# A change to a kernel

A Trainium2 kernel in Tile for eight cores. Each change is traced through the code before it is run; then its result is given, and at the end why.

## The inputs

From the reference program:

~~~python
kernel_name = 'mk_vit_tower_d1_tok_img1024_r4_26cbeb'
~~~

The reference program's inputs, by name, type and shape, before any split over the cores:

~~~text
x: bfloat16 [32, 3, 112, 112]
L0_tok_W: bfloat16 [256, 768]
L0_tok_b: bfloat16 [256]
L0_attn_w_attn: bfloat16 [256, 768]
L0_attn_w_proj: bfloat16 [256, 256]
L0_attn_lambda_q1: bfloat16 [8]
L0_attn_lambda_q2: bfloat16 [8]
L0_attn_lambda_k1: bfloat16 [8]
L0_attn_lambda_k2: bfloat16 [8]
L0_attn_gamma: bfloat16 [16]
L0_ffn_Wg: bfloat16 [16, 256]
L0_ffn_We_gate: bfloat16 [16, 128, 256]
L0_ffn_We_up: bfloat16 [16, 128, 256]
L0_ffn_We_down: bfloat16 [16, 256, 128]
L0_ffn_Ws_gate: bfloat16 [512, 256]
L0_ffn_Ws_up: bfloat16 [512, 256]
L0_ffn_Ws_down: bfloat16 [256, 512]
L0_ffn_Wsg: bfloat16 [1, 256]
~~~

## The kernel

This version passes the check below.

~~~python
import ml_dtypes
import numpy as np
import concourse.bass as bass
import concourse.tile as tile
from concourse import mybir
from concourse.kernels.custom_comms.mesh import tile_mesh_allgather_device
F32 = mybir.dt.float32
I32 = mybir.dt.int32
BF = mybir.dt.bfloat16
ACT = mybir.ActivationFunctionType
ALU = mybir.AluOpType
AX = mybir.AxisListType
PS = bass.MemoryType.PSUM
NEG = -1.0e30
LN_EPS = 1e-5
def input_shard_spec():
    return {"x": (("core_a", "core_b", "hbm"), None, None, None)}
def _tables():
    idn = np.eye(128, dtype=np.float32)
    hm = np.zeros((128, 4), np.float32)
    for p in range(128):
        hm[p, (p % 32) // 8] = 0.125
    i2 = np.zeros((128, 128), np.float32)
    mask_s = np.zeros((128, 49), np.float32)
    mask_t = np.zeros((128, 49), np.float32)
    negi = np.zeros((128, 98), np.float32)
    for h in (0, 64):
        for t in range(49):
            i2[h + t, t] = 1.0
            i2[h + t, 64 + t] = 1.0
            mask_s[h + t, t + 1:] = NEG
            mask_t[h + t, :t] = NEG
    for i in range(2):
        for t in range(49):
            negi[64 * i + t, 49 * i + t] = -1.0
    esel = np.zeros((128, 8, 49), np.float32)
    for r in range(4):
        for cj in range(8):
            esel[32 * r + cj, cj, :] = 1.0
    ta = np.concatenate([idn, hm], axis=1)
    tb = np.concatenate([i2, mask_s, mask_t, negi, esel.reshape(128, -1)], axis=1)
    return ta.astype(ml_dtypes.bfloat16), tb.astype(ml_dtypes.bfloat16)
RSEED = float(0x5F3759DF - (1 << 22))
def kernel(tc, ins, outs):
    nc = tc.nc
    out = outs[0]
    tab_a, tab_b = _tables()
    ta_d = nc.inline_tensor(tab_a, "tab_a")
    tb_d = nc.inline_tensor(tab_b, "tab_b")
    nosync = mybir.DependencyInfo(mybir.DependencyClass.NoSync, mybir.DependencyReason.DATA)
    with (
        tc.tile_pool(name="const", bufs=1) as cp,
        tc.tile_pool(name="wk", bufs=1) as wk,
        tc.tile_pool(name="rot", bufs=2) as rot,
        tc.tile_pool(name="hps", bufs=1, space=PS) as hps,
        tc.tile_pool(name="sps", bufs=2, space=PS) as sps,
        tc.tile_pool(name="bps", bufs=2, space=PS) as bps,
    ):
        def big(name, dt=F32):
            n = 512 if dt == F32 else 1024
            return bps.tile([128, 2, n], dt, name=name, tag="big")
        def sm(name):
            return sps.tile([128, 512], F32, name=name, tag="sm")
        xin = cp.tile([84, 1792], BF, name="xin")
        xsrc = ins["x"].rearrange("b c (g y) w -> (b c g) (y w)", g=7)
        nc.sync.dma_start(out=xin[:, 0:896], in_=xsrc[:, 0:896])
        nc.sync.dma_start(out=xin[:, 896:1792], in_=xsrc[:, 896:1792])
        ta = cp.tile([128, 132], BF, name="ta")
        nc.scalar.dma_start(out=ta[:], in_=ta_d[:, :])
        idb = ta[:, 0:128]
        wt = cp.tile([128, 6, 256], BF, name="wt")
        nc.sync.dma_start_transpose(out=wt[:], in_=ins["L0_tok_W"][:, :])
        brow = cp.tile([1, 256], BF, name="brow")
        nc.scalar.dma_start(out=brow[:], in_=ins["L0_tok_b"][:].rearrange("(o d) -> o d", o=1))
        wqkv = cp.tile([128, 2, 768], BF, name="wqkv")
        nc.scalar.dma_start(out=wqkv[:], in_=ins["L0_attn_w_attn"].rearrange("(k p) n -> p k n", p=128))
        lv = cp.tile([128, 4, 8], BF, name="lv")
        for i, k in enumerate(("lambda_q1", "lambda_q2", "lambda_k1", "lambda_k2")):
            nc.gpsimd.dma_start(out=lv[:, i, :], in_=ins["L0_attn_" + k][:].rearrange("(o d) -> o d", o=1).to_broadcast([128, 8]))
        tb = cp.tile([128, tab_b.shape[1]], BF, name="tb")
        nc.gpsimd.dma_start(out=tb[:], in_=tb_d[:, :])
        i2 = tb[:, 0:128]
        mask_s = tb[:, 128:177]
        mask_t = tb[:, 177:226]
        negi = tb[:, 226:324]
        esel = tb[:, 324:716].rearrange("p (c m) -> p c m", c=8)
        wproj = cp.tile([128, 2, 256], BF, name="wproj")
        wpv = ins["L0_attn_w_proj"].rearrange("(c r q) n -> c q r n", c=2, r=2)
        for c in range(2):
            nc.gpsimd.dma_start(out=wproj[64 * c:64 * c + 64], in_=wpv[c])
        gam = cp.tile([128, 1], BF, name="gam")
        with nc.allow_non_contiguous_dma(reason="16-value gamma and 256-value gate row"):
            nc.gpsimd.dma_start(out=gam[:, :], in_=ins["L0_attn_gamma"][:].rearrange("(o d u) -> o d u", o=1, u=1).to_broadcast([8, 16, 1]))
            wgt = cp.tile([128, 2, 32], BF, name="wgt")
            nc.gpsimd.dma_start(out=wgt[:, :, 16:17], in_=ins["L0_ffn_Wsg"].rearrange("o (k p) -> p k o", p=128))
        NE = 20
        wg = cp.tile([128, 2, NE * 128], BF, name="wg")
        wu = cp.tile([128, 2, NE * 128], BF, name="wu")
        wd = cp.tile([128, NE, 256], BF, name="wd")
        nc.sync.dma_start_transpose(out=wgt[:, :, 0:16], in_=ins["L0_ffn_Wg"][:, :])
        nc.sync.dma_start_transpose(out=wg[:, :, 2048:2560], in_=ins["L0_ffn_Ws_gate"][:, :])
        nc.sync.dma_start_transpose(out=wu[:, :, 2048:2560], in_=ins["L0_ffn_Ws_up"][:, :])
        nc.sync.dma_start_transpose(out=wd[:, 16:20, :], in_=ins["L0_ffn_Ws_down"][:, :])
        for q in range(4):
            e0 = 4 * q
            nc.sync.dma_start_transpose(out=wg[:, :, 512 * q:512 * q + 512], in_=ins["L0_ffn_We_gate"][e0:e0 + 4].rearrange("e h d -> (e h) d"))
            nc.sync.dma_start_transpose(out=wu[:, :, 512 * q:512 * q + 512], in_=ins["L0_ffn_We_up"][e0:e0 + 4].rearrange("e h d -> (e h) d"))
            nc.sync.dma_start_transpose(out=wd[:, e0:e0 + 4, :].rearrange("p e d -> p (e d)"), in_=ins["L0_ffn_We_down"][e0:e0 + 4].rearrange("e d h -> (e d) h"))
        nc.scalar.preload_act_table_set("natural_log_exp_and_others")
        warm = cp.tile([128, 512], BF, name="warm")
        nc.vector.memset(warm[:], 0.0)
        ones = cp.tile([1, 128], BF, name="ones")
        nc.vector.memset(ones[:], 1.0)
        epsb = cp.tile([128, 1], F32, name="epsb")
        nc.vector.memset(epsb[:, 0:1], LN_EPS)
        xh = wk.tile([128, 2, 4, 64], BF, name="xh")
        xl = wk.tile([128, 2, 4, 64], BF, name="xl")
        nc.gpsimd.memset(xh[:], 0.0)
        nc.gpsimd.memset(xl[:], 0.0)
        vaug = wk.tile([128, 2, 16, 32], F32, name="vaug")
        nc.gpsimd.memset(vaug[:], 0.0)
        nc.gpsimd.memset(vaug[:, :, :, 16:17], 1.0)
        msb = [wk.tile([128, 2, 32], BF, name=f"msb{u}") for u in range(4)]
        for m in msb:
            nc.gpsimd.memset(m[:], 0.0)
        sqs = [wk.tile([98, 8, 17], F32, name=f"sq{u}") for u in range(4)]
        for q_ in sqs:
            nc.gpsimd.memset(q_[:, :, 16:17], 8.0e-5)
        nwarm = [0]
        def warm_hb(n):
            for _ in range(n):
                nc.tensor.matmul(hb[1][:, 256:512], warm[:, 0:128], warm[:, 0:256], start=False, stop=True, skip_group_check=True)
        def keep_warm(n, dst=None):
            if dst is None:
                nwarm[0] += 1
                dst = big(f"wps{nwarm[0]}")[:, 0, :]
            for _ in range(n):
                nc.tensor.matmul(dst, warm[:, 0:128], warm[:, 0:dst.shape[-1]], start=True, stop=True, skip_group_check=True)
        with tc.manual_schedule(engines={mybir.EngineType.PE}):
            keep_warm(6)
            xps = [sps.tile([128, 1024], BF, name=f"xps{h}", tag="sm") for h in range(2)]
            xr = wk.tile([84, 7, 16, 16], BF, name="xr")
            xiv = xin[:].rearrange("p (y g w) -> p g y w", y=16, g=7)
            for h in range(2):
                xl_ = nc.vector.tensor_copy(xr[:, :, 8 * h:8 * h + 8, :], xiv[:, :, 8 * h:8 * h + 8, :])
            for h in range(2):
                for gx in range(7):
                    src = xr[:, gx, 8 * h:8 * h + 8, :].rearrange("p y w -> p (y w)")
                    nc.tensor.transpose(xps[h][:, 84 * gx:84 * gx + 84], src, idb[0:84, 0:84])
            keep_warm(2)
            pat = wk.tile([128, 2, 3, 4, 49], BF, name="pat")
            for p in range(2):
                for h in range(2):
                    for b in (2 * p, 2 * p + 1):
                        src = xps[h][:, 0:588].rearrange("p (x b c g) -> p b c g x", x=7, b=4, c=3)[:, b]
                        dst = pat[:, h, :, b].rearrange("p c (g x) -> p c g x", g=7)
                        if h == 0:
                            pc_ = nc.vector.tensor_copy(dst, src)
                        else:
                            nc.scalar.copy(dst, src)
            idf = cp.tile([128, 128], F32, name="idf")
            ic = nc.vector.tensor_copy(idf[:], idb)
            hmask = cp.tile([128, 4], F32, name="hmask")
            hc = nc.vector.tensor_copy(hmask[:], ta[:, 128:132])
            for x_ in (ic, hc):
                tc.add_manual_dep(x_.ins, pc_.ins.name, nosync, reason="after patches")
            hb = [hps.tile([128, 512], F32, name=f"hb{p}") for p in range(2)]
            for p in range(2):
                for h in range(2):
                    for c in range(3):
                        nc.tensor.matmul(hb[p][0:98, 0:256], pat[:, h, c, 2 * p:2 * p + 2, :].rearrange("q b t -> q (b t)"), wt[:, 2 * c + h, :],
                                         start=(h == 0 and c == 0), stop=False, skip_group_check=True)
                nc.tensor.matmul(hb[p][0:98, 0:256], ones[:, 0:98], brow[:], start=False, stop=True, skip_group_check=True)
            keep_warm(3)
        def rsqrt_col(v, scale, bias, nm):
            n = v.shape[0]
            hv = rot.tile([n, 1], F32, name=f"hv{nm}")
            nc.vector.tensor_scalar(hv[:], v, 0.5 * scale, 0.5 * bias, op0=ALU.mult, op1=ALU.add)
            y = rot.tile([n, 3], F32, name=f"ry{nm}")
            b = rot.tile([n, 2], F32, name=f"rb{nm}")
            nc.vector.tensor_scalar(y[:, 0:1].bitcast(I32), hv[:].bitcast(I32), -0.5, RSEED, op0=ALU.mult, op1=ALU.add)
            for i in range(2):
                yi = y[:, i:i + 1]
                nc.vector.tensor_scalar(b[:, i:i + 1], yi, yi, hv[:], op0=ALU.mult, op1=ALU.mult)
                nc.vector.scalar_tensor_tensor(y[:, i + 1:i + 2], b[:, i:i + 1], 1.5, yi, op0=ALU.subtract, op1=ALU.mult)
            return y[:, 2:3]
        exps = []
        lns = {}
        def ln_stats(nm, p, on_act):
            st = rot.tile([98, 6], F32, name=f"st{nm}{p}")
            nc.vector.bn_stats(st[:], hb[p][0:98, 0:256])
            mv = rot.tile([98, 2], F32, name=f"mv{nm}{p}")
            nc.vector.bn_aggr(mv[:], st[:])
            if on_act:
                lv_ = rot.tile([98, 2], F32, name=f"lv{nm}{p}")
                nc.scalar.activation(lv_[:, 0:1], mv[:, 1:2], ACT.Ln, bias=epsb[0:98, 0:1])
                exps.append(nc.scalar.activation(lv_[:, 1:2], lv_[:, 0:1], ACT.Exp, scale=-0.5))
                rs = lv_[:, 1:2]
            else:
                rs = rsqrt_col(mv[:, 1:2], 1.0, LN_EPS, f"{nm}{p}")
            lns[nm, p] = (mv, rs)
        def ln_apply(nm, p):
            mv, rs = lns[nm, p]
            xn = wk.tile([98, 256], F32, name=f"xn{nm}{p}")
            for k in range(2):
                nc.vector.tensor_scalar(xn[:, 128 * k:128 * k + 128], hb[p][0:98, 128 * k:128 * k + 128], mv[:, 0:1], rs, op0=ALU.subtract, op1=ALU.mult)
            return xn
        kt = [wk.tile([128, 2, 98], F32, name=f"kt{p}") for p in range(2)]
        qsb = [wk.tile([128, 2, 98], F32, name=f"qsb{p}") for p in range(2)]
        qbd = [wk.tile([128, 2, 4, 98], F32, name=f"qbd{p}") for p in range(2)]
        qks, vpss = [None] * 2, [None] * 2
        def ln_t(p, wu_):
            xn = ln_apply("a", p)
            xt = sm(f"xt{p}")
            keep_warm(wu_, xt[:])
            for k in range(2):
                nc.tensor.transpose(xt[:, 98 * k:98 * k + 98], xn[:, 128 * k:128 * k + 128], idf[0:98, 0:98])
            sv = xt[:, 0:196].rearrange("q (k i t) -> q k i t", k=2, i=2)
            hv = xh[:, :, 2 * p:2 * p + 2, 0:49]
            nc.scalar.copy(hv, sv)
            nc.vector.tensor_tensor(xl[:, :, 2 * p:2 * p + 2, 0:49], sv, hv, op=ALU.subtract)
        def qk_mm(p, lo, wu_=0):
            if not lo:
                qks[p] = sm(f"qk{p}")
                keep_warm(wu_, qks[p][:])
            qkv = qks[p][:, 0:392].rearrange("q (z c t) -> q z c t", z=2, c=2)
            src = xl if lo else xh
            for z in (0, 1):
                for c in range(2):
                    for k in range(2):
                        nc.tensor.matmul(qkv[:, z, c], wqkv[:, k, 256 * z + 128 * c:256 * z + 128 * c + 128],
                                         src[:, k, 2 * p:2 * p + 2, 0:49], start=(not lo and k == 0 and z == 0 and c == 0), stop=lo, skip_group_check=True)
            if lo:
                nc.scalar.copy(qsb[p][:], qkv[:, 0])
                nc.scalar.copy(kt[p][:], qkv[:, 1])
                for j in range(4):
                    if j != 2:
                        nc.vector.tensor_scalar(qbd[p][:, :, j, :], qsb[p][:], hmask[:, j:j + 1], None, op0=ALU.mult)
                    else:
                        nc.scalar.mul(qbd[p][:, :, j, :], qsb[p][:], hmask[:, j:j + 1])
        def v_mm(p, lo, wu_=0):
            if not lo:
                vpss[p] = sm(f"vps{p}")
                keep_warm(wu_, vpss[p][:])
            src = xl if lo else xh
            for k in range(2):
                nc.tensor.matmul(vpss[p][:, 0:256], src[:, k, 2 * p:2 * p + 2, :].rearrange("q i t -> q (i t)"),
                                 wqkv[:, k, 512:768], start=(not lo and k == 0), stop=lo, skip_group_check=True)
            if lo:
                nc.scalar.copy(vaug[:, p, :, 0:16], vpss[p][:, 0:256].rearrange("q (n d) -> q n d", d=16))
        nlam = cp.tile([128, 1], F32, name="nlam")
        gam4 = cp.tile([128, 1], F32, name="gam4")
        def consts(after):
            lp = cp.tile([128, 2, 8], F32, name="lp")
            a = nc.vector.tensor_tensor(lp[:], lv[:, 0:2, :], lv[:, 2:4, :], op=ALU.mult)
            g = nc.vector.tensor_scalar(gam4[:], gam[:], 3.2, None, op0=ALU.mult)
            for x in (a, g):
                tc.add_manual_dep(x.ins, after.ins.name, nosync, reason="late constants")
            ls = cp.tile([128, 2], F32, name="ls")
            nc.vector.tensor_reduce(ls[:], lp[:], axis=AX.X, op=ALU.add)
            le = cp.tile([128, 2], F32, name="le")
            exps.append(nc.scalar.activation(le[:], ls[:], ACT.Exp))
            nc.vector.tensor_scalar(nlam[:], le[:, 1:2], le[:, 0:1], 0.2, op0=ALU.subtract, op1=ALU.subtract)
        sts, pts, opss, o2s, maxs = {}, {}, {}, {}, {}
        def mask_mm(dst, mask):
            for rl in range(2):
                nc.tensor.matmul(dst[:, rl, 0:392], i2[64 * rl:64 * rl + 49, :],
                                 mask[64 * rl:64 * rl + 49, :].unsqueeze(1).to_broadcast([49, 8, 49]),
                                 start=True, stop=False, skip_group_check=True)
        def scores(us, ut):
            if us is not None:
                sb = big(f"sb{us}")
                mask_mm(sb, mask_s)
            if ut is not None:
                st = sts[ut] = big(f"st{ut}")
                mask_mm(st, mask_t)
            for c in range(2):
                if ut is not None:
                    p, rr = divmod(ut, 2)
                    for i in range(2):
                        for rl in range(2):
                            r = 2 * rr + rl
                            tok = slice(49 * i, 49 * i + 49)
                            nc.tensor.matmul(st[64 * i:64 * i + 49, rl, 196 * c:196 * c + 196],
                                             kt[p][32 * r:32 * r + 32, c, tok], qbd[p][32 * r:32 * r + 32, c, :, tok],
                                             start=False, stop=False, skip_group_check=True)
                if us is not None:
                    p, rr = divmod(us, 2)
                    for j in range(4):
                        for i in range(2):
                            for rl in range(2):
                                r = 2 * rr + rl
                                tok = slice(49 * i, 49 * i + 49)
                                cj = 4 * c + j
                                nc.tensor.matmul(sb[64 * i:64 * i + 49, rl, 49 * cj:49 * cj + 49],
                                                 qbd[p][32 * r:32 * r + 32, c, j, tok], kt[p][32 * r:32 * r + 32, c, tok],
                                                 start=False, stop=True, skip_group_check=True)
            if us is not None:
                maxs[us] = nc.vector.tensor_reduce(msb[us][:, :, 0:8], sb[:, :, 0:392].rearrange("p r (h s) -> p r h s", h=8),
                                                   axis=AX.X, op=ALU.max)
        mtss = {}
        def neg_max(u):
            rr = u % 2
            st = sts[u]
            for rl in range(2):
                r = 2 * rr + rl
                nc.tensor.matmul(st[32 * r:32 * r + 32, 0, 392:490], msb[u][:, rl, :], negi, start=False, stop=True, skip_group_check=True)
            mts = mtss[u] = rot.tile([128, 98], BF, name=f"mts{u}", tag="mts")
            nc.scalar.copy(mts[64 * rr:64 * rr + 64, :], st[64 * rr:64 * rr + 64, 0, 392:490])
        def softmax_t(u):
            rr = u % 2
            st, mts = sts[u], mtss[u]
            for cj in range(8):
                for i in range(2):
                    for rl in range(2):
                        r = 2 * rr + rl
                        nc.tensor.matmul(st[64 * i:64 * i + 49, rl, 49 * cj:49 * cj + 49],
                                         esel[32 * r:32 * r + 32, cj, :], mts[32 * r:32 * r + 32, 49 * i:49 * i + 49],
                                         start=False, stop=True, skip_group_check=True)
            pt = wk.tile([128, 2, 8, 49], F32, name=f"pt{u}")
            exps.append(nc.scalar.activation(pt[:].rearrange("p r h t -> p r (h t)"), st[:, :, 0:392], ACT.Exp))
            pts[u] = pt
        ots = {}
        def pv(u, warmups=0):
            p, rr = divmod(u, 2)
            pt = pts[u]
            if u >= 2:
                ob = big(f"ops{u}")
                ops = [ob[:, i, :] for i in range(2)]
            else:
                ops = [sm(f"ops{u}{i}")[:] for i in range(2)]
            keep_warm(warmups, ops[0])
            for rl in range(2):
                r = 2 * rr + rl
                for c in range(2):
                    for jj in range(2):
                        for i in range(2):
                            qd = 2 * c + jj
                            nc.tensor.matmul(ops[i][32 * qd:32 * qd + 32, 98 * rl:98 * rl + 98],
                                             vaug[64 * i:64 * i + 49, p, 8 * c + 2 * r + jj, :],
                                             pt[64 * i:64 * i + 49, rl, 4 * c + 2 * jj:4 * c + 2 * jj + 2, :],
                                             start=True, stop=True)
            ot = ots[u] = wk.tile([128, 4, 2, 49], F32, name=f"ot{u}")
            for i in range(2):
                otc = nc.scalar.copy(ot[:, :, i, :], ops[i][:, 0:196].rearrange("q (m t) -> q m t", m=4))
            if u == 3:
                exps.append(otc)
        pst = {}
        def post_a(u):
            ot = ots[u]
            tps = sm(f"tps{u}")
            tq = tps[0:98, :].rearrange("t (a c r q) -> t a r c q", a=2, c=2, r=2)
            for rl in range(2):
                for a in range(2):
                    nc.tensor.transpose(tq[:, a, rl], ot[:, 2 * rl + a].rearrange("q i t -> q (i t)"), idf[:])
            tv = tps[0:98, :].rearrange("t (a n d) -> t a n d", a=2, n=8, d=32)
            rc = rot.tile([98, 2, 8], F32, name=f"rc{u}")
            nc.vector.reciprocal(rc[:], tv[:, :, :, 16])
            aa = rot.tile([98, 2, 8, 16], F32, name=f"aa{u}")
            nc.vector.tensor_tensor(aa[:], tv[:, :, :, 0:16], rc[:].unsqueeze(3).to_broadcast([98, 2, 8, 16]), op=ALU.mult)
            oo = rot.tile([98, 8, 16], F32, name=f"oo{u}")
            nc.vector.scalar_tensor_tensor(oo[:], aa[:, 1], nlam[0:98], aa[:, 0], op0=ALU.mult, op1=ALU.add)
            sq = sqs[u]
            nc.vector.scalar_tensor_tensor(sq[:, :, 0:16], oo[:], 0.5, oo[:], op0=ALU.mult, op1=ALU.mult)
            hv = rot.tile([98, 8], F32, name=f"rh{u}")
            nc.vector.tensor_reduce(hv[:], sq[:], axis=AX.X, op=ALU.add)
            pst[u] = (oo, hv)
        def post_b(u, on_act):
            oo, hv = pst[u]
            y = rot.tile([98, 3, 8], F32, name=f"yy{u}")
            if on_act:
                nc.scalar.activation(y[:, 0], hv[:], ACT.Ln, scale=2.0)
                exps.append(nc.scalar.activation(y[:, 2], y[:, 0], ACT.Exp, scale=-0.5))
            else:
                g = rot.tile([98, 2, 8], F32, name=f"yg{u}")
                b = rot.tile([98, 2, 8], F32, name=f"yb{u}")
                nc.vector.tensor_scalar(y[:, 0].bitcast(I32), hv[:].bitcast(I32), -0.5, RSEED, op0=ALU.mult, op1=ALU.add)
                nc.vector.tensor_tensor(g[:, 0], hv[:], y[:, 0], op=ALU.mult)
                nc.vector.tensor_tensor(b[:, 0], g[:, 0], y[:, 0], op=ALU.mult)
                nc.vector.scalar_tensor_tensor(y[:, 1], b[:, 0], 1.5, y[:, 0], op0=ALU.subtract, op1=ALU.mult)
                nc.vector.scalar_tensor_tensor(g[:, 1], b[:, 0], 1.5, g[:, 0], op0=ALU.subtract, op1=ALU.mult)
                nc.vector.tensor_tensor(b[:, 1], g[:, 1], y[:, 1], op=ALU.mult)
                nc.vector.scalar_tensor_tensor(y[:, 2], b[:, 1], 1.5, y[:, 1], op0=ALU.subtract, op1=ALU.mult)
            o2 = o2s[u] = rot.tile([98, 8, 16], F32, name=f"o2{u}")
            nc.vector.tensor_tensor(o2[:], oo[:], y[:, 2].unsqueeze(2).to_broadcast([98, 8, 16]), op=ALU.mult)
        xos = {}
        def proj_t(u):
            op_ = sm(f"op{u}")
            nc.tensor.transpose(op_[:, 0:98], o2s[u][:].rearrange("t n d -> t (n d)"), idf[0:98, 0:98])
            xoh = rot.tile([128, 98], BF, name=f"xoh{u}")
            xol = rot.tile([128, 98], BF, name=f"xol{u}")
            nc.scalar.mul(xoh[:], op_[:, 0:98], gam4[:])
            nc.vector.scalar_tensor_tensor(xol[:], op_[:, 0:98], gam4[:], xoh[:], op0=ALU.mult, op1=ALU.subtract)
            xos[u] = (xoh, xol)
        def proj(u):
            p, rr = divmod(u, 2)
            for src in xos[u]:
                nc.tensor.matmul(hb[p][0:98, 0:256], src[:], wproj[:, rr, :], start=False, stop=True, skip_group_check=True)
        xb = [wk.tile([128, 2, 98], BF, name=f"xb{p}") for p in range(2)]
        xbl = [wk.tile([128, 2, 98], BF, name=f"xbl{p}") for p in range(2)]
        wr = [wk.tile([98, 17], BF, name=f"wr{p}") for p in range(2)]
        silus = []
        x2s, lgs = {}, {}
        xms = {}
        def ln2_n(p, on_act):
            ln_stats("b", p, on_act)
            xms[p] = ln_apply("b", p)
        def ln2_t(p):
            xm = xms[p]
            x2 = sm(f"x2{p}")
            for k in range(2):
                nc.tensor.transpose(x2[:, 98 * k:98 * k + 98], xm[:, 128 * k:128 * k + 128], idf[0:98, 0:98])
            sv = x2[:, 0:196].rearrange("q (k t) -> q k t", k=2)
            if p == 0:
                nc.vector.tensor_copy(xb[p][:], sv)
            else:
                nc.scalar.copy(xb[p][:], sv)
            nc.vector.tensor_tensor(xbl[p][:], sv, xb[p][:], op=ALU.subtract)
        def router(p):
            lg = sm(f"lg{p}")
            n = 0
            for src in (xb[p], xbl[p]):
                for k in range(2):
                    nc.tensor.matmul(lg[0:98, 0:17], src[:, k, :], wgt[:, k, 0:17], start=(n == 0), stop=(n == 3))
                    n += 1
            ll = rot.tile([98, 16], F32, name=f"ll{p}")
            nc.vector.tensor_copy(ll[:], lg[0:98, 0:16])
            t8 = rot.tile([98, 8], F32, name=f"t8{p}")
            nc.vector.max(t8[:], ll[:])
            th = rot.tile([98, 2], F32, name=f"th{p}")
            nc.vector.tensor_tensor(th[:, 0:1], t8[:, 0:1], t8[:, 1:2], op=ALU.subtract)
            nc.vector.tensor_copy(th[:, 1:2], lg[0:98, 16:17])
            tt = rot.tile([98, 2], F32, name=f"tt{p}")
            silus.append(nc.scalar.activation(tt[:], th[:], ACT.Tanh, scale=0.5))
            w2 = rot.tile([98, 1], F32, name=f"w2{p}")
            nc.vector.tensor_scalar(w2[:], tt[:, 0:1], -0.5, 0.5, op0=ALU.mult, op1=ALU.add)
            nc.vector.tensor_scalar(wr[p][:, 16:17], tt[:, 1:2], 0.5, 0.5, op0=ALU.mult, op1=ALU.add)
            nc.vector.memset(t8[:, 2:8], 3.0e38)
            ml = rot.tile([98, 16], F32, name=f"ml{p}")
            nc.vector.match_replace(out=ml[:], in_to_replace=t8[:], in_values=ll[:], imm_value=-3.0e38)
            sel = rot.tile([98, 16], F32, name=f"sel{p}")
            nc.vector.tensor_tensor(sel[:], ml[:], ll[:], op=ALU.not_equal)
            eq = rot.tile([98, 16], F32, name=f"eq{p}")
            nc.vector.tensor_scalar(eq[:], ll[:], t8[:, 0:1], tt[:, 0:1], op0=ALU.is_equal, op1=ALU.mult)
            nc.vector.scalar_tensor_tensor(wr[p][:, 0:16], eq[:], w2[:], sel[:], op0=ALU.add, op1=ALU.mult)
        every = wk.tile([98, 2, 8, 256], BF, name="every")
        hus = {}
        def moe_up(p, g):
            gu = big(f"gu{p}{g}")
            for z, w in ((0, wg), (1, wu)):
                for e in range(4):
                    m = 4 * g + e
                    for k in range(2):
                        nc.tensor.matmul(gu[:, z, 98 * e:98 * e + 98], w[:, k, 128 * m:128 * m + 128], xb[p][:, k, :],
                                         start=(k == 0), stop=(k == 1), skip_group_check=True)
            sg = rot.tile([128, 392], BF, name=f"sg{p}{g}", tag="sg")
            silus.append(nc.scalar.activation(sg[:], gu[:, 0, 0:392], ACT.Silu))
            if p == 0:
                us = rot.tile([128, 392], BF, name=f"us{p}{g}", tag="us")
                nc.scalar.copy(us[:], gu[:, 1, 0:392])
                hu = hus[p, g] = wk.tile([128, 392], BF, name=f"hu{p}{g}")
                nc.vector.tensor_tensor(hu[:], sg[:], us[:], op=ALU.mult)
            else:
                hu = hus[p, g] = wk.tile([128, 392], F32, name=f"hu{p}{g}")
                nc.vector.tensor_tensor(hu[:], sg[:], gu[:, 1, 0:392], op=ALU.mult)
        hhs = {}
        def moe_w(p, g):
            wbp = sm(f"wb{p}{g}")
            for e in range(1 if g == 4 else 4):
                m = 4 * g + e
                nc.tensor.matmul(wbp[:, 98 * e:98 * e + 98], wr[p][:, m:m + 1].to_broadcast([98, 128]),
                                 idb[0:98, 0:98], start=True, stop=True, skip_group_check=True)
            hh = hhs[p, g] = rot.tile([128, 4, 98], BF, name=f"hh{p}{g}", tag="hh")
            huv = hus[p, g][:].rearrange("p (e t) -> p e t", e=4)
            ne = 1 if g == 4 else 4
            wsrc = wbp[:, 0:98 * ne].rearrange("p (e t) -> p e t", e=ne)
            if p == 0:
                ws = rot.tile([128, ne, 98], BF, name=f"ws{p}{g}", tag=f"ws{ne}")
                nc.scalar.copy(ws[:], wsrc)
                wsrc = ws[:]
            if g == 4:
                wsrc = wsrc.to_broadcast([128, 4, 98])
            (nc.gpsimd if p == 0 else nc.vector).tensor_tensor(hh[:], huv, wsrc, op=ALU.mult)
        def moe_down(p, g):
            for e in range(4):
                nc.tensor.matmul(hb[p][0:98, 0:256], hhs[p, g][:, e, :], wd[:, 4 * g + e, :],
                                 start=False, stop=True, skip_group_check=True)
        def gather(p):
            mine = wk.tile([98, 256], BF, name=f"mine{p}")
            nc.scalar.copy(mine[:], hb[p][0:98, 0:256])
            ev = every[:, p]
            tile_mesh_allgather_device(tc, ev, mine[:], "R p f -> S p R f", replica_groups=[list(range(8))])
            ov = out.rearrange("(r p i) t d -> p (i t) r d", r=8, p=2)[p]
            nc.sync.dma_start(out=ov, in_=ev)
        with tc.manual_schedule(engines={mybir.EngineType.PE, mybir.EngineType.Activation}):
            ln_stats("a", 0, True)
            ln_stats("a", 1, True)
            ln_t(0, 0)
            qk_mm(0, False, 2)
            qk_mm(0, True)
            ln_t(1, 2)
            v_mm(0, False, 1)
            scores(0, None)
            qk_mm(1, False)
            qk_mm(1, True)
            v_mm(0, True)
            v_mm(1, False, 1)
            v_mm(1, True)
            consts(maxs[0])
            scores(1, 0)
            neg_max(0)
            warm_hb(3)
            softmax_t(0)
            warm_hb(6)
            scores(2, 1)
            neg_max(1)
            pv(0)
            softmax_t(1)
            warm_hb(4)
            post_a(0)
            scores(3, 2)
            neg_max(2)
            pv(1)
            softmax_t(2)
            warm_hb(4)
            post_b(0, True)
            proj_t(0)
            post_a(1)
            warm_hb(2)
            scores(None, 3)
            neg_max(3)
            warm_hb(2)
            pv(2)
            softmax_t(3)
            proj(0)
            warm_hb(2)
            post_b(1, True)
            post_a(2)
            proj_t(1)
            pv(3)
            warm_hb(4)
            proj(1)
            post_b(2, True)
            ln2_n(0, True)
            warm_hb(2)
            post_a(3)
            warm_hb(8)
            proj_t(2)
            warm_hb(2)
            ln2_t(0)
            with tc.high_priority(offset=2000):
                post_b(3, False)
            warm_hb(3)
            proj(2)
            warm_hb(2)
        with tc.manual_schedule(engines={mybir.EngineType.PE}):
            router(0)
            moe_up(0, 4)
            with tc.high_priority(offset=2000):
                proj_t(3)
            moe_up(0, 0)
            with tc.high_priority(offset=2000):
                proj(3)
                ln2_n(1, False)
            moe_up(0, 1)
            moe_up(0, 2)
            moe_w(0, 4)
            moe_w(0, 0)
            with tc.high_priority(offset=2000):
                ln2_t(1)
            moe_up(0, 3)
            moe_down(0, 4)
            router(1)
            moe_w(0, 1)
            moe_down(0, 0)
            moe_up(1, 4)
            moe_w(0, 2)
            moe_down(0, 1)
            moe_up(1, 0)
            moe_w(0, 3)
            moe_down(0, 2)
            moe_up(1, 1)
            moe_down(0, 3)
            gather(0)
            moe_w(1, 4)
            moe_up(1, 2)
            moe_w(1, 0)
            moe_down(1, 4)
            moe_up(1, 3)
            moe_w(1, 1)
            moe_down(1, 0)
            moe_w(1, 2)
            moe_down(1, 1)
            moe_w(1, 3)
            moe_down(1, 2)
            moe_down(1, 3)
            gather(1)
        pre = nc.scalar.preload_act_table_set("silu_and_others")
        for x in exps:
            tc.add_manual_dep(pre.ins, x.ins.name, nosync, reason="table order")
        for x in silus:
            tc.add_manual_dep(x.ins, pre.ins.name, nosync, reason="table order")
~~~

## The check

Each version is built for the chip and then run in the instruction-level simulator with its race detector on. The run must end, and the outputs must be finite and agree with the reference within bounds. A version can fail by a data race, a semaphore race, a deadlock, NaN or inf, wrong values, a read of memory that it has not written, or a refusal by the build. The simulator fills memory that was never written with NaN and refuses most reads of bytes that still belong to an earlier tile. Tile gives a tile its slot at its first write; tiles of one tag take their slots in the order in which the code first writes them, while other ready work may be reordered; a deadlock over slots is found when the kernel is built. The race detector takes semaphore waits and drains, with what follows from them, as order. Queue order serves between TensorE's matmuls and transposes, except in the row-tile case below; on another engine it does not order a compute instruction's write after an earlier compute instruction's read, whatever the distance. It also counts as data races, when nothing orders them, two engines on one PSUM bank and 32-partition quadrant, reads included; two matmuls from different row tiles of one tiling mode into one bank and quadrant; and two Pool instructions in which different Q7 cores both read or both write the same 16 partitions, the cores being counted from each operand's start partition. A wait on an engine's compute instruction covers its earlier compute instructions. Most reads of SBUF or PSUM bytes last written under another tensor's name are refused, padding included.

## Change 1, to the kernel above

~~~diff
--- before.py
+++ after.py
@@ -22,23 +22,23 @@
         hm[p, (p % 32) // 8] = 0.125
     i2 = np.zeros((128, 128), np.float32)
     mask_s = np.zeros((128, 49), np.float32)
-    mask_t = np.zeros((128, 49), np.float32)
     negi = np.zeros((128, 98), np.float32)
+    mcols = np.zeros((128, 56), np.float32)
+    esel = np.zeros((128, 8, 64), np.float32)
     for h in (0, 64):
         for t in range(49):
             i2[h + t, t] = 1.0
             i2[h + t, 64 + t] = 1.0
             mask_s[h + t, t + 1:] = NEG
-            mask_t[h + t, :t] = NEG
+            mcols[h + t, t + 1:49] = -NEG
+            esel[h + 8 + t, :, t] = 1.0
+        for cj in range(8):
+            esel[h + cj, cj, 0:49] = 1.0
     for i in range(2):
         for t in range(49):
             negi[64 * i + t, 49 * i + t] = -1.0
-    esel = np.zeros((128, 8, 49), np.float32)
-    for r in range(4):
-        for cj in range(8):
-            esel[32 * r + cj, cj, :] = 1.0
     ta = np.concatenate([idn, hm], axis=1)
-    tb = np.concatenate([i2, mask_s, mask_t, negi, esel.reshape(128, -1)], axis=1)
+    tb = np.concatenate([i2, mask_s, negi, mcols, esel.reshape(128, -1)], axis=1)
     return ta.astype(ml_dtypes.bfloat16), tb.astype(ml_dtypes.bfloat16)
 RSEED = float(0x5F3759DF - (1 << 22))
 def kernel(tc, ins, outs):
@@ -81,9 +81,9 @@
         nc.gpsimd.dma_start(out=tb[:], in_=tb_d[:, :])
         i2 = tb[:, 0:128]
         mask_s = tb[:, 128:177]
-        mask_t = tb[:, 177:226]
-        negi = tb[:, 226:324]
-        esel = tb[:, 324:716].rearrange("p (c m) -> p c m", c=8)
+        negi = tb[:, 177:275]
+        mcols = tb[:, 275:331]
+        esel = tb[:, 331:843].rearrange("p (c m) -> p c m", c=8)
         wproj = cp.tile([128, 2, 256], BF, name="wproj")
         wpv = ins["L0_attn_w_proj"].rearrange("(c r q) n -> c q r n", c=2, r=2)
         for c in range(2):
@@ -120,9 +120,10 @@
         vaug = wk.tile([128, 2, 16, 32], F32, name="vaug")
         nc.gpsimd.memset(vaug[:], 0.0)
         nc.gpsimd.memset(vaug[:, :, :, 16:17], 1.0)
-        msb = [wk.tile([128, 2, 32], BF, name=f"msb{u}") for u in range(4)]
+        msb = [wk.tile([128, 2, 64], BF, name=f"msb{u}") for u in range(4)]
         for m in msb:
-            nc.gpsimd.memset(m[:], 0.0)
+            for rl in range(2):
+                nc.gpsimd.tensor_copy(m[:, rl, 8:64], mcols)
         sqs = [wk.tile([98, 8, 17], F32, name=f"sq{u}") for u in range(4)]
         for q_ in sqs:
             nc.gpsimd.memset(q_[:, :, 16:17], 8.0e-5)
@@ -205,7 +206,9 @@
             for k in range(2):
                 nc.vector.tensor_scalar(xn[:, 128 * k:128 * k + 128], hb[p][0:98, 128 * k:128 * k + 128], mv[:, 0:1], rs, op0=ALU.subtract, op1=ALU.mult)
             return xn
-        kt = [wk.tile([128, 2, 98], F32, name=f"kt{p}") for p in range(2)]
+        kt = [wk.tile([128, 2, 2, 64], F32, name=f"kt{p}") for p in range(2)]
+        for k_ in kt:
+            nc.gpsimd.memset(k_[:, :, :, 49:64], 0.0)
         qsb = [wk.tile([128, 2, 98], F32, name=f"qsb{p}") for p in range(2)]
         qbd = [wk.tile([128, 2, 4, 98], F32, name=f"qbd{p}") for p in range(2)]
         qks, vpss = [None] * 2, [None] * 2
@@ -232,7 +235,7 @@
                                          src[:, k, 2 * p:2 * p + 2, 0:49], start=(not lo and k == 0 and z == 0 and c == 0), stop=lo, skip_group_check=True)
             if lo:
                 nc.scalar.copy(qsb[p][:], qkv[:, 0])
-                nc.scalar.copy(kt[p][:], qkv[:, 1])
+                nc.scalar.copy(kt[p][:, :, :, 0:49], qkv[:, 1].rearrange("q c (i t) -> q c i t", i=2))
                 for j in range(4):
                     if j != 2:
                         nc.vector.tensor_scalar(qbd[p][:, :, j, :], qsb[p][:], hmask[:, j:j + 1], None, op0=ALU.mult)
@@ -262,29 +265,29 @@
             exps.append(nc.scalar.activation(le[:], ls[:], ACT.Exp))
             nc.vector.tensor_scalar(nlam[:], le[:, 1:2], le[:, 0:1], 0.2, op0=ALU.subtract, op1=ALU.subtract)
         sts, pts, opss, o2s, maxs = {}, {}, {}, {}, {}
-        def mask_mm(dst, mask):
+        sbs = {}
+        def s_mask(u):
+            sb = sbs[u] = big(f"sb{u}")
             for rl in range(2):
-                nc.tensor.matmul(dst[:, rl, 0:392], i2[64 * rl:64 * rl + 49, :],
-                                 mask[64 * rl:64 * rl + 49, :].unsqueeze(1).to_broadcast([49, 8, 49]),
+                nc.tensor.matmul(sb[:, rl, 0:392], i2[64 * rl:64 * rl + 49, :],
+                                 mask_s[64 * rl:64 * rl + 49, :].unsqueeze(1).to_broadcast([49, 8, 49]),
                                  start=True, stop=False, skip_group_check=True)
+        def t_init(u):
+            sts[u] = big(f"st{u}")
         def scores(us, ut):
-            if us is not None:
-                sb = big(f"sb{us}")
-                mask_mm(sb, mask_s)
-            if ut is not None:
-                st = sts[ut] = big(f"st{ut}")
-                mask_mm(st, mask_t)
             for c in range(2):
                 if ut is not None:
+                    st = sts[ut]
                     p, rr = divmod(ut, 2)
                     for i in range(2):
                         for rl in range(2):
                             r = 2 * rr + rl
                             tok = slice(49 * i, 49 * i + 49)
-                            nc.tensor.matmul(st[64 * i:64 * i + 49, rl, 196 * c:196 * c + 196],
-                                             kt[p][32 * r:32 * r + 32, c, tok], qbd[p][32 * r:32 * r + 32, c, :, tok],
-                                             start=False, stop=False, skip_group_check=True)
+                            nc.tensor.matmul(st[64 * i:64 * i + 64, rl, 196 * c:196 * c + 196],
+                                             kt[p][32 * r:32 * r + 32, c, i, :], qbd[p][32 * r:32 * r + 32, c, :, tok],
+                                             start=(c == 0), stop=False, skip_group_check=True)
                 if us is not None:
+                    sb = sbs[us]
                     p, rr = divmod(us, 2)
                     for j in range(4):
                         for i in range(2):
@@ -293,29 +296,25 @@
                                 tok = slice(49 * i, 49 * i + 49)
                                 cj = 4 * c + j
                                 nc.tensor.matmul(sb[64 * i:64 * i + 49, rl, 49 * cj:49 * cj + 49],
-                                                 qbd[p][32 * r:32 * r + 32, c, j, tok], kt[p][32 * r:32 * r + 32, c, tok],
+                                                 qbd[p][32 * r:32 * r + 32, c, j, tok], kt[p][32 * r:32 * r + 32, c, i, 0:49],
                                                  start=False, stop=True, skip_group_check=True)
             if us is not None:
                 maxs[us] = nc.vector.tensor_reduce(msb[us][:, :, 0:8], sb[:, :, 0:392].rearrange("p r (h s) -> p r h s", h=8),
                                                    axis=AX.X, op=ALU.max)
         mtss = {}
         def neg_max(u):
-            rr = u % 2
-            st = sts[u]
+            mp = sm(f"mp{u}")
             for rl in range(2):
-                r = 2 * rr + rl
-                nc.tensor.matmul(st[32 * r:32 * r + 32, 0, 392:490], msb[u][:, rl, :], negi, start=False, stop=True, skip_group_check=True)
+                nc.tensor.matmul(mp[64 * rl:64 * rl + 64, 0:98], msb[u][:, rl, :], negi, start=True, stop=True, skip_group_check=True)
             mts = mtss[u] = rot.tile([128, 98], BF, name=f"mts{u}", tag="mts")
-            nc.scalar.copy(mts[64 * rr:64 * rr + 64, :], st[64 * rr:64 * rr + 64, 0, 392:490])
+            nc.scalar.copy(mts[:], mp[:, 0:98])
         def softmax_t(u):
-            rr = u % 2
             st, mts = sts[u], mtss[u]
             for cj in range(8):
                 for i in range(2):
                     for rl in range(2):
-                        r = 2 * rr + rl
-                        nc.tensor.matmul(st[64 * i:64 * i + 49, rl, 49 * cj:49 * cj + 49],
-                                         esel[32 * r:32 * r + 32, cj, :], mts[32 * r:32 * r + 32, 49 * i:49 * i + 49],
+                        nc.tensor.matmul(st[64 * i:64 * i + 64, rl, 49 * cj:49 * cj + 49],
+                                         esel[64 * rl:64 * rl + 64, cj, :], mts[64 * rl:64 * rl + 64, 49 * i:49 * i + 49],
                                          start=False, stop=True, skip_group_check=True)
             pt = wk.tile([128, 2, 8, 49], F32, name=f"pt{u}")
             exps.append(nc.scalar.activation(pt[:].rearrange("p r h t -> p r (h t)"), st[:, :, 0:392], ACT.Exp))
@@ -342,9 +341,7 @@
                                              start=True, stop=True)
             ot = ots[u] = wk.tile([128, 4, 2, 49], F32, name=f"ot{u}")
             for i in range(2):
-                otc = nc.scalar.copy(ot[:, :, i, :], ops[i][:, 0:196].rearrange("q (m t) -> q m t", m=4))
-            if u == 3:
-                exps.append(otc)
+                nc.scalar.copy(ot[:, :, i, :], ops[i][:, 0:196].rearrange("q (m t) -> q m t", m=4))
         pst = {}
         def post_a(u):
             ot = ots[u]
@@ -407,7 +404,8 @@
             xms[p] = ln_apply("b", p)
         def ln2_t(p):
             xm = xms[p]
-            x2 = sm(f"x2{p}")
+            xl2 = x2s[p] = big(f"x2{p}")
+            x2 = xl2[:, 0, :]
             for k in range(2):
                 nc.tensor.transpose(x2[:, 98 * k:98 * k + 98], xm[:, 128 * k:128 * k + 128], idf[0:98, 0:98])
             sv = x2[:, 0:196].rearrange("q (k t) -> q k t", k=2)
@@ -417,7 +415,7 @@
                 nc.scalar.copy(xb[p][:], sv)
             nc.vector.tensor_tensor(xbl[p][:], sv, xb[p][:], op=ALU.subtract)
         def router(p):
-            lg = sm(f"lg{p}")
+            lg = x2s[p][:, 1, :]
             n = 0
             for src in (xb[p], xbl[p]):
                 for k in range(2):
@@ -492,7 +490,8 @@
             tile_mesh_allgather_device(tc, ev, mine[:], "R p f -> S p R f", replica_groups=[list(range(8))])
             ov = out.rearrange("(r p i) t d -> p (i t) r d", r=8, p=2)[p]
             nc.sync.dma_start(out=ov, in_=ev)
-        with tc.manual_schedule(engines={mybir.EngineType.PE, mybir.EngineType.Activation}):
+        HP = lambda: tc.high_priority(offset=2000)
+        with tc.manual_schedule(engines={mybir.EngineType.PE}):
             ln_stats("a", 0, True)
             ln_stats("a", 1, True)
             ln_t(0, 0)
@@ -500,78 +499,74 @@
             qk_mm(0, True)
             ln_t(1, 2)
             v_mm(0, False, 1)
+            s_mask(0)
+            t_init(0)
             scores(0, None)
+            scores(None, 0)
+            neg_max(0)
             qk_mm(1, False)
             qk_mm(1, True)
+            softmax_t(0)
             v_mm(0, True)
-            v_mm(1, False, 1)
+            v_mm(1, False)
             v_mm(1, True)
             consts(maxs[0])
-            scores(1, 0)
-            neg_max(0)
-            warm_hb(3)
-            softmax_t(0)
-            warm_hb(6)
+            s_mask(1)
+            scores(1, None)
+            pv(0)
+            t_init(1)
+            neg_max(1)
+            s_mask(2)
             scores(2, 1)
-            neg_max(1)
-            pv(0)
             softmax_t(1)
-            warm_hb(4)
             post_a(0)
+            s_mask(3)
+            pv(1)
+            t_init(2)
+            neg_max(2)
             scores(3, 2)
-            neg_max(2)
-            pv(1)
             softmax_t(2)
-            warm_hb(4)
             post_b(0, True)
+            post_a(1)
             proj_t(0)
-            post_a(1)
-            warm_hb(2)
+            t_init(3)
+            pv(2)
+            neg_max(3)
             scores(None, 3)
-            neg_max(3)
-            warm_hb(2)
-            pv(2)
+            post_b(1, True)
             softmax_t(3)
+            post_a(2)
             proj(0)
-            warm_hb(2)
-            post_b(1, True)
-            post_a(2)
             proj_t(1)
             pv(3)
-            warm_hb(4)
             proj(1)
             post_b(2, True)
             ln2_n(0, True)
-            warm_hb(2)
-            post_a(3)
-            warm_hb(8)
+            with HP():
+                post_a(3)
+            ln2_t(0)
             proj_t(2)
-            warm_hb(2)
-            ln2_t(0)
-            with tc.high_priority(offset=2000):
-                post_b(3, False)
-            warm_hb(3)
+            with HP():
+                post_b(3, True)
+            router(0)
             proj(2)
-            warm_hb(2)
-        with tc.manual_schedule(engines={mybir.EngineType.PE}):
-            router(0)
             moe_up(0, 4)
-            with tc.high_priority(offset=2000):
+            with HP():
                 proj_t(3)
             moe_up(0, 0)
-            with tc.high_priority(offset=2000):
+            with HP():
                 proj(3)
                 ln2_n(1, False)
             moe_up(0, 1)
-            moe_up(0, 2)
             moe_w(0, 4)
             moe_w(0, 0)
-            with tc.high_priority(offset=2000):
+            moe_up(0, 2)
+            moe_down(0, 4)
+            with HP():
                 ln2_t(1)
+            moe_w(0, 1)
             moe_up(0, 3)
-            moe_down(0, 4)
             router(1)
-            moe_w(0, 1)
             moe_down(0, 0)
             moe_up(1, 4)
             moe_w(0, 2)
~~~

### Trace

1. Hunks in order.
 - `_tables`: `mask_t` goes; `mcols` [128,56] arrives; `esel` becomes [128,8,64], period 64.
 - Slices of `tb` move.
 - `msb` grows to [128,2,64], filled from `mcols` by Pool instead of zeros.
 - `kt` becomes [128,2,2,64] with columns 49:64 zeroed by Pool; the ACT copy fills 0:49.
 - `scores` is split into `s_mask`, `t_init` and `scores`; `st` has no mask matmul and takes `start=(c == 0)` with M=64.
 - `neg_max` uses an `sm` tile `mp`; `softmax_t` uses K=64, M=64.
 - `exps.append(otc)` goes.
 - `x2` and `lg` share a `big` tile.
 - The schedule is PE-only manual, reordered, with no `warm_hb`, and uses `post_b(3, True)`.

2. Table widths. 128+49+98+56+512 = 843. The slices are 0:128, 128:177, 177:275, 275:331 and 331:843, so they match the concatenation order exactly. The `tb` tile takes its width from `tab_b.shape[1]`.

3. Does the mask survive algebraically? `mp` row 64rl+m, column 49i+t is the sum over k of `msb[k, rl, m]` times `negi[k, 49i+t]`. Only k=64i+t is nonzero.
 - Rows m=0..7 give -max for that head and query.
 - Rows m=8+s give -`mcols[64i+t, s]`, which is -1e30 for s>t and 0 otherwise.
 - Rows 57..63 give 0.

 `esel[64rl+k, cj, s]` picks k=cj and k=8+s. So `st[64i+s, rl, 49cj+t]` receives -max, plus -1e30 where key s is after query t. The deleted `mask_t[h + t, :t] = NEG` masked the same triangle. First row s=0: nothing masked. s=48: t<48 masked. The two `esel` fills use rows 0..7 and 8..56 of each half and never collide. Zero times 1e30 is finite, and bf16 holds 1e30.

4. Are all bytes written before they are read? `negi` contracts 128 rows, so `msb` rows 49..63 count too.
 - `msb` columns 0:8 there come from `sb`, which `s_mask` writes on all 128 partitions through the 128 columns of `i2`. Columns 8:64 come from the Pool copy.
 - `mp[:, 0:98]` is covered by two 64-row matmuls, so `mts[:]` is whole.
 - The Exp reads `st[:, :, 0:392]` on 128 partitions. Scores write `64 * i:64 * i + 64` and both 196-column halves, with stationary columns 49..63 supplied by `nc.gpsimd.memset(k_[:, :, :, 49:64], 0.0)`.

 Nothing is left unwritten.

5. Written bits of `st`. For bank rl, c=0 i=0 clears quadrants 0-1 and writes columns 0:196; c=0 i=1 does the same on quadrants 2-3. At c=1, `start=False` meets clear bits on 196:392 and overwrites. The zero region covers the bank and the written quadrants, as the Trainium skill's PSUM page says, so no other group is hurt. The `esel` matmuls then add. In `mp`, both `start=True` matmuls cover disjoint quadrants.

6. Row tiles. Scores into bank rl use row 32(2rr+rl), K=32. `softmax_t` uses row 64rl, K=64, again one row tile per bank. For u=1, rl=0, scores sit on rows 64..95 and the `esel` rows are 0..63, with `neg_max(1)` issued before `scores(2, 1)`, so queue order is what separates them. Is that counted? The check names different row tiles of one tiling mode; a 32-row mode against a 64-row mode is not one. `sb` already has the same kind of pair, K=49 mask then K=32 scores. This is a residual concern, not a finding.

7. Slots of `big` (two slots, PE first writes in order): sb0, st0, sb1, sb2, st1, sb3, st2, ops2, st3, ops3, x20, gu04, gu00 and so on. `t_init(1)` calls `tile()` before sb2, but writes come later and the slot goes with the first write.
 - First: sb1 needs sb0, freed by its reduce.
 - Middle: sb3 needs sb2 reduced. st2, inside `scores(3, 2)` with sb3 still open, needs st1, whose Exp needs `softmax_t(1)`, already issued.
 - ops2 follows sb3's reduce; st3 follows st2's Exp; x20 follows st3's Exp.
 - x20 stays until `router(0)`; gu04 takes ops3's slot; gu00 comes after the router's matmuls.
 - x21 is held across gu03, which uses the other slot, and `router(1)` follows without another `big` tile between.

 No PE instruction waits on a later one.

8. Slots of `sm`: xt0, qk0, xt1, vps0, mp0, qk1, vps1. vps0 stays open from `v_mm(0, False)` to `v_mm(0, True)`. mp0 takes xt1's slot and is freed by the `mts` copy; qk1 then takes it. vps1 comes after both parts of qk1 and vps0. Then ops00, ops01, mp1, tps0, ops10, ops11, mp2, tps1, op0, mp3, tps2, op1, tps3, op2, op3, wb04: each earlier reader depends only on PE work already issued. The `hh` pair: hh04, hh00, then hh01 after `moe_down(0, 4)`, and hh02 after `moe_down(0, 0)`. That closes.

9. ACT order without the manual chain. `pre` waits for every Exp, now including that of `post_b(3, True)`, which needs only `post_a(3)`, issued before `router(0)`. Tanh and Silu wait for `pre`. Each Ln feeds an Exp in `exps`, so none lands after the table switch. Dropping `otc` loses only a copy, which the ScalarE page lists as filler in every set. There is no cycle: `ln2_n(1, False)` uses no table.

10. `lg` in bank 1 of x20 while DVE reads bank 0: separate banks, as the PSUM page requires. The name `x2s` exists before `ln2_t`. `lg[0:98, 0:17]` has its own start.

11. Remaining legality. The Pool copies read SBUF `tb` and write SBUF; all start at partition 0. The ACT copy of `qkv[:, 1]` splits 98 into 2 by 49, matching `kt[..., 0:49]`. Removing `warm_hb` touches only `hb[1]` columns 256:512, which nothing reads. SBUF growth is a few KiB at most, far from full. `moe_w(0, g)` always follows `moe_up(0, g)`.

12. Weighing. No fault was found. The riskiest new access is the K=64 `esel` matmul onto `st` after K=32 scores from other rows; the differing tiling mode closes it. Next is the slot order, closed by `softmax_t(1)` standing before `scores(3, 2)`. The forecast is a pass.

Verdict before the run: it passes the check (chance of passing: 82 in 100).

### Result

The version passed the check.

## Why change 1 passed

A near version read memory that it had not written, or went out of bounds:

~~~text
concourse.bass_interp.WorkerFailure: Worker process crashed during simulation: 1 (exit code 1), 2 (exit code 1), 3 (exit code 1), 4 (exit code 1), 5 (exit code 1), 6 (exit code 1), 7 (exit code 1), 8 (exit code 1)
Worker 1 raised RuntimeError: Attempt to read data for psum tensor st0_336 (id: 13) accessed memory that's potentially conflicting with
- wps3_250 (line 61, id: 7)
(The other workers' errors are in this exception's `raised`, and on stderr.)
~~~

From that version to this one (the hunks that bear on the fault; 2 others are left out):

~~~diff
--- before.py
+++ after.py
@@ -207,5 +207,7 @@
                 nc.vector.tensor_scalar(xn[:, 128 * k:128 * k + 128], hb[p][0:98, 128 * k:128 * k + 128], mv[:, 0:1], rs, op0=ALU.subtract, op1=ALU.mult)
             return xn
-        kt = [wk.tile([128, 2, 98], F32, name=f"kt{p}") for p in range(2)]
+        kt = [wk.tile([128, 2, 2, 64], F32, name=f"kt{p}") for p in range(2)]
+        for k_ in kt:
+            nc.gpsimd.memset(k_[:, :, :, 49:64], 0.0)
         qsb = [wk.tile([128, 2, 98], F32, name=f"qsb{p}") for p in range(2)]
         qbd = [wk.tile([128, 2, 4, 98], F32, name=f"qbd{p}") for p in range(2)]
@@ -272,7 +274,5 @@
                                  start=True, stop=False, skip_group_check=True)
         def t_init(u):
-            st = sts[u] = big(f"st{u}")
-            for rl in range(2):
-                nc.tensor.matmul(st[:, rl, 0:1], warm[:, 0:128], warm[:, 0:1], start=True, stop=False, skip_group_check=True)
+            sts[u] = big(f"st{u}")
         def scores(us, ut):
             for c in range(2):
@@ -284,7 +284,7 @@
                             r = 2 * rr + rl
                             tok = slice(49 * i, 49 * i + 49)
-                            nc.tensor.matmul(st[64 * i:64 * i + 49, rl, 196 * c:196 * c + 196],
-                                             kt[p][32 * r:32 * r + 32, c, tok], qbd[p][32 * r:32 * r + 32, c, :, tok],
-                                             start=False, stop=False, skip_group_check=True)
+                            nc.tensor.matmul(st[64 * i:64 * i + 64, rl, 196 * c:196 * c + 196],
+                                             kt[p][32 * r:32 * r + 32, c, i, :], qbd[p][32 * r:32 * r + 32, c, :, tok],
+                                             start=(c == 0), stop=False, skip_group_check=True)
                 if us is not None:
                     sb = sbs[us]
~~~

The easiest place to break was rows 49..63 of each half of `st`. The softmax matmuls write `st[64 * i:64 * i + 64, rl, 49 * cj:49 * cj + 49]` with `start=False`, so they add wherever written bits are set. The Trainium skill's PSUM page gives the deciding rule: a matmul write sets the bits of its columns on all 32 partitions of a touched quadrant, so rows it did not write get accumulated onto stale data.

The near version started only `st[:, rl, 0:1]` and then wrote scores to 49 rows. In columns 1 to 391 of bank 0, rows 49..63 of each half still held the earlier tile's data, with their bits set by the score writes; `keep_warm` had written only bank 0 of its `big` tiles (`[:, 0, :]`). Its message names `st0_336` against `wps3_250`. Both have tag `big` with two slots; counting `wps1`, `wps2`, `wps3`, `sb0`, `st0` puts the two in one slot. The message names no instruction; the reader is likely the first 64-row softmax matmul.

The passing version writes 64 rows, using `kt[p][32 * r:32 * r + 32, c, i, :]` with columns 49:64 zeroed, and `start=(c == 0)`. At c=0 this clears each bank's touched quadrants; c=1 overwrites the other 196 columns. Every row is thus written as `st` before anything accumulates. The original kernel was protected by `mask_mm`, which started all 128 rows over columns 0:392. The near version on a chip: not run.

The trace in hindsight. The forecast was right. Steps 4 and 5 decided it: 64-row score writes over both 196-column halves, the zeroed `kt` columns, and the clear at c=0 with overwriting at c=1. The 843 columns, the mask triangle and the `big`, `sm` and `hh` orders recount correctly. Step 6 left the 64-row against 32-row pair open; the pass shows the detector does not report it in this program, and settles nothing about the chip. Step 5 did not spell out that stale rows 49..63 would be accumulated onto if scores stayed at 49 rows. No step rested on left-out lines.

To carry over. When a full-height PSUM initialising matmul is removed, check that the first writes cover every row and column that a later `start=False` matmul touches; the written bits of a quadrant are set even on rows the earlier matmul skipped.
